# A change to a kernel

A Trainium2 kernel in Tile. Each change is traced through the code before it is run; then its result is given, and at the end why.

## The inputs

From the reference program:

~~~python
kernel_name = 'mk_conv_attn_hybrid_d2_conv_nhwc128_90e233'
def setup_inputs(seed: int = 0):
    np.random.seed(seed)
    _w = jnp.asarray
    def _rec_inputs():
        import jax
        import jax.numpy as jnp
        _gk = jax.random.key(seed)
        x = -0.0005207 + 1.001 * jax.random.normal(jax.random.fold_in(_gk, 1), (4, 32, 128, 128), jnp.float32)
        return x
    x = _rec_inputs()
    def _L0_conv_setup():
        import jax, jax.numpy as jnp
        import numpy as np
        R = 2
        key = jax.random.key(seed)
        k1, k2 = jax.random.split(key)
        x = jax.random.normal(k1, (4, 32, 128, 128), dtype=jnp.float32)
        gamma = jax.random.normal(k2, (1,), dtype=jnp.float32)
        return {'x': x, 'gamma': gamma}
    _L0_conv_all = _L0_conv_setup()
    _L0_conv_in = {k: v for k, v in _L0_conv_all.items() if k in ('gamma', )}
    del _L0_conv_all
    def _L1_attn_setup():
        import jax, jax.numpy as jnp
        import numpy as np
        B, N, D = (8, 8192, 128)
        H, KQ = (8, 64)
        key = jax.random.key(seed)
        k1, k2, k3, k4 = jax.random.split(key, 4)
        std = 0.02
        x = jax.random.normal(k1, (B, N, D), dtype=jnp.float32)
        Wk = jax.random.normal(k2, (H, KQ, D), dtype=jnp.float32) * std
        Wq = jax.random.normal(k3, (H, KQ, D), dtype=jnp.float32) * std
        Wv = jax.random.normal(k4, (H, D, D), dtype=jnp.float32) * std
        return {'x': x, 'Wk': Wk, 'Wq': Wq, 'Wv': Wv}
    _L1_attn_all = _L1_attn_setup()
    _L1_attn_in = {k: v for k, v in _L1_attn_all.items() if k in ('Wk', 'Wq', 'Wv', )}
    del _L1_attn_all
    def _L1_ffn_setup():
        import jax, jax.numpy as jnp
        import numpy as np
        B, N, D, C, E, K = (8, 8192, 128, 128, 8, 2)
        key = jax.random.key(seed)
        k0, k1, k2 = jax.random.split(key, 3)
        x = jax.random.normal(k0, (B, N, D), dtype=jnp.float32)
        router_w = jax.random.normal(k1, (D, E), dtype=jnp.float32) * 0.05
        router_b = jnp.zeros((E,), dtype=jnp.float32)
        expert_w = jax.random.normal(k2, (E, D, C), dtype=jnp.float32) * (1.0 / np.sqrt(D))
        expert_b = jnp.zeros((E, C), dtype=jnp.float32)
        return {'x': x, 'router_w': router_w, 'router_b': router_b, 'expert_w': expert_w, 'expert_b': expert_b}
    _L1_ffn_all = _L1_ffn_setup()
    _L1_ffn_in = {k: v for k, v in _L1_ffn_all.items() if k in ('router_w', 'router_b', 'expert_w', 'expert_b', )}
    del _L1_ffn_all
    return {
        "x": x,
        "L0_conv_gamma": _L0_conv_in["gamma"],
        "L1_attn_Wk": _L1_attn_in["Wk"],
        "L1_attn_Wq": _L1_attn_in["Wq"],
        "L1_attn_Wv": _L1_attn_in["Wv"],
        "L1_ffn_router_w": _L1_ffn_in["router_w"],
        "L1_ffn_router_b": _L1_ffn_in["router_b"],
        "L1_ffn_expert_w": _L1_ffn_in["expert_w"],
        "L1_ffn_expert_b": _L1_ffn_in["expert_b"],
    }
~~~

## The kernel

This version passes the check below. Parts that the changes do not touch are left out, as marked.

~~~python
from contextlib import ExitStack
from functools import partial
from itertools import chain
from types import SimpleNamespace
import concourse.bass as bass
import concourse.tile as tile
from concourse import mybir
from concourse.bass import ts
from concourse.masks import make_identity
# ... lines 10 to 15 stand in the diff
PSUM = bass.MemoryType.PSUM
@with_exitstack
def kernel_body(
    ctx: ExitStack,
    tc: tile.TileContext,
    x: bass.AP,
# ... lines 22 to 30 left out
):
    nc = tc.nc
    P = 128
    B, C, H, W = x.shape
    N = (H // 2) * (W // 2)
    NB = N // P
    CH = 512
    NCH = N // CH
    NJ = CH // P
    HW2 = W // 2
    KT = 32
    S = 32
# ... lines 43 to 49 stand in the diff
    opool = ctx.enter_context(tc.tile_pool(name="opool", bufs=NCH + 2))
    ppool = ctx.enter_context(tc.tile_pool(name="ppool", bufs=6))
    fpool = ctx.enter_context(tc.tile_pool(name="fpool", bufs=3))
# ... lines 53 to 63 stand in the diff
    make_identity(nc, ident)
    neg_half = const.tile([P, 1], F32, tag="neg_half", name="neg_half")
    nc.gpsimd.memset(neg_half, -0.5)
    rank = const.tile([P, 1, E], F32, tag="rank", name="rank")
    for e in range(E):
        nc.gpsimd.memset(rank[:, :, e : e + 1], float(E - e))
# ... lines 70 to 82 stand in the diff
            if at % gap == 0 and threads:
                live.append(threads.pop(0))
            for _ in range(2):
                live = [th for th in live if next(th, "end") != "end"]
                if not live and not threads:
                    return
                yield
    def idle(n):
# ... lines 91 to 98 stand in the diff
            if done in held:
                held.remove(done)
                evict(bank)
        held.append(done)
        return bank, done
    def load_weights():
# ... lines 105 to 121 stand in the diff
        yield from idle(2)
        for g in range(NH // 4):
            yield
            full = []
            for nm, all_heads in (("pa", at_sb), ("pv", wvx)):
                dst = all_heads[:, 4 * g : 4 * g + 4, :D]
                pa, done = hold(
# ... lines 129 to 145 left out
        pw, done = hold("pw", sums_done)
# ... lines 147 to 151 left out
        for h in range(2):
            half, dev = (w[:, 4 * h : 4 * h + 4, :] for w in (ew_sb, eb))
            def centre(pc, half=half, dev=dev):
                nc.vector.tensor_tensor(dev, dev, pc.rearrange("p (e d) -> p e d", d=D), ALU.subtract)
                nc.vector.scalar_tensor_tensor(half, dev, 1.0 / D, half, ALU.mult, ALU.add)
            yield
            pc, done = hold(f"pc_{h}", centre)
# ... lines 159 to 164 stand in the diff
        src = tokens(x, b)
        for s in range(2):
            for r1 in range(2):
# ... lines 168 to 174 stand in the diff
        st["qT"][2 * kc + 1] = qT[:, 1]
        yield
        yield
        yield from idle(1)
        def load_half(g, pt):
            nc.vector.tensor_copy(
# ... lines 181 to 183 left out
        for g in range(2):
            yield
            pt, done = hold(f"ptq_{b}_{kc}_{g}", partial(load_half, g))
# ... lines 187 to 199 left out
            sq = work.tile([P, NJ, P], F32, tag="sq", name=f"sq_{b}_{kc}_{s}", bufs=1)
# ... lines 201 to 214 left out
            qn = npool.tile([P, CH], F32, tag="qn", name=f"qn_{b}_{2 * kc + s}")
# ... lines 216 to 223 left out
    clock = [0]
# ... lines 225 to 231 left out
        due = [f for at, f in queued if at <= tick[0]]
# ... lines 233 to 236 left out
        pg = ps_g.tile([P, CH], F32, tag="pg", name=f"pg_{b}_{i}_{jc}")
# ... lines 238 to 256 left out
    def attend(b, st):
        qT, qn = st.setdefault("qT", {}), st.setdefault("qn", {})
        st["sums"] = sums = stat.tile([P, NB, NCH + 1], F32, tag="sums", name=f"sums_{b}")
# ... lines 260 to 262 left out
        for i in range(NCH):
# ... lines 264 to 269 left out
                    row["po"] = ps_o.tile([P, CH], F32, tag="po", name=f"po_{b}_{i}")
# ... lines 271 to 276 left out
                    nc.vector.tensor_copy(o, row["po"])
                    st["o"].append(o)
            def below(tiles, blks, i=i, values=values):
                def emptied(pt):
                    gd = ppool.tile([P, CH], F32, tag="pr", name=f"gd_{b}_{i}_{blks[0]}")
                    at = 0
# ... lines 283 to 289 left out
                pt, done = hold(f"ptd_{b}_{i}_{blks[0]}", emptied)
                at = 0
# ... lines 292 to 296 left out
            def move(F, i, jc):
                G = gpool.tile([P, 4, NJ, P], F32, tag="G", name=f"G_{b}_{i}_{jc}")
                for a in range(4):
                    for q in range(4):
                        nc.sync.dma_start(
                            G[ts(q, S), a].rearrange("p ib f -> p (ib f)"),
                            F[ts(a, S), q].rearrange("p ib j c -> p (ib j c)"),
                        )
# ... lines 305 to 315 stand in the diff
                    yield
                    tick[0] += 1
                    pe = ps_e.tile([P, CH], F32, tag="pe", name=f"pe_{b}_back_{j}")
                    nc.tensor.matmul(pe, qn[i][:, ts(j, P)], qn[jc], start=True, stop=True)
                    pr = ppool.tile([P, CH], F32, tag="pr", name=f"pr_{b}_back_{j}")
                    nc.scalar.activation(pr, pe, AF.Exp, accum_out=sums[:, NJ * i + j, jc : jc + 1])
# ... lines 322 to 330 left out
                for j in range(NJ):
# ... lines 332 to 337 left out
                    pr = ppool.tile([P, CH], F32, tag="pr", name=f"pr_{b}_{i}_{t}")
# ... lines 339 to 358 left out
            yield
    def layer1(b, st):
        alone = b == B - 1
        T = big1.tile([P, KT, D], F32, tag="T", name=f"T_{b}")
        xn = big1.tile([P, KT, D], F32, tag="xn", name=f"xn_{b}")
# ... lines 364 to 370 stand in the diff
            bs = stat.tile([P, 16, 6], F32, tag="bs", name=f"bs_{nm}_{b}_{r0}")[:, :nr]
            return bs, [partial(nc.vector.bn_stats, bs[:, j, :], T[:, r0 + j, :]) for j in range(nr)]
        def close_stats(nm, r0, nr, bs):
            rows = slice(r0, r0 + nr)
            rs, nb = ((rsa, nba) if nm == "a" else (rsf, nbf))
            rs, nb = rs[:, rows], nb[:, rows]
            sv = stat.tile([P, 16, 2], F32, tag="sv", name=f"sv_{nm}_{b}_{r0}")[:, :nr]
            nc.vector.tensor_tensor(sv, bs[:, :, 1:3], bs[:, :, 4:6], ALU.add)
            dm = stat.tile([P, 16, 1], F32, tag="dm", name=f"dm_{nm}_{b}_{r0}")[:, :nr]
            nc.vector.tensor_tensor(dm, bs[:, :, 1:2], bs[:, :, 4:5], ALU.subtract)
            nc.vector.scalar_tensor_tensor(dm, dm, 32.0, dm, ALU.mult, ALU.mult)
            nc.vector.tensor_tensor(dm, dm, sv[:, :, 1:2], ALU.add)
# ... lines 383 to 391 stand in the diff
        def transpose_rows(g):
            pt, done = hold(f"ptx_{b}_{g}", partial(keep_rows, g))
            for j in range(4):
                nc.tensor.transpose(pt[:, ts(j, P)], xn[:, 4 * g + j, :], ident)
            return done
        def keep_rows(g, pt):
# ... lines 398 to 410 stand in the diff
            if not gram_bank:
                gram_bank.append(ps_y.tile([P, CH], F32, tag="py", name=f"pgram_{b}"))
            for k in rows:
                nc.tensor.matmul(gram_bank[0][:, :D], xn[:, k, :], xn[:, k, :], start=(k == 0), stop=(k == KT - 1))
        def close_rows(kc):
# ... lines 416 to 421 stand in the diff
            wide = work.tile([P, NJ, 2, 64], F32, tag="grp", name=f"rdx_{b}_{kc}", bufs=2)
            for s in range(2):
                one = rd[:, ts(s, NJ)][:, :, None]
                nc.vector.tensor_scalar(wide[:, :, s], one.to_broadcast([P, NJ, 64]), gam, None, ALU.mult)
            df = work.tile([P, 8, HW2, 2], F32, tag="wide", name=f"df_{b}_{kc}")
            def divide(pb):
                for s in range(2):
                    own = slice(s * 64, s * 64 + 64)
                    o = st["o"][2 * kc + s]
                    for r2 in range(2):
                        rows = slice(r2 * 64, r2 * 64 + 64)
                        nc.vector.tensor_tensor(
                            df[own, :, :, r2],
                            o[rows].rearrange("p (k w) -> p k w", w=HW2),
                            pb[own].rearrange("p (k w) -> p k w", w=HW2),
                            ALU.mult,
                        )
            yield
            pb, done = hold(f"pbd_{b}_{kc}", divide)
            for j in range(NJ):
# ... lines 442 to 452 stand in the diff
                if j == 3:
                    yield
                    yield
            close_stats("a", 8 * kc, 8, bs)
            yield from idle(1 if late_rows else 2)
            k = 8 * kc
# ... lines 459 to 472 left out
            if alone and kc < 3:
                for g in (2 * kc, 2 * kc + 1):
                    yield
                    done = transpose_rows(g)
                    yield
                    done()
        def matrix(between=()):
            gram = work.tile([P, D], F32, tag="gram", name=f"gram_{b}", bufs=1)
            nc.vector.tensor_copy(gram, gram_bank[0][:, :D])
            nc.vector.reciprocal(sda, rsa)
            gv = work.tile([P, NH, D + E], F32, tag="wide", name=f"gv_{b}")
# ... lines 484 to 498 stand in the diff
            pm, done = hold(f"pm_{b}", lambda p: nc.vector.tensor_copy(matx[:, : D + E], p[:, : D + E]))
            for h in range(NH):
                nc.tensor.matmul(pm[:, : D + E], at_sb[:, h, :], gv[:, h, :], start=(h == 0), stop=(h == NH - 1))
            yield
            done()
        def attend_rows(u, j0, bank):
# ... lines 505 to 510 left out
        def router_rows(eng, r0, nr, la):
            sh = [P, nr, E]
            rows = slice(r0, r0 + nr)
# ... lines 514 to 517 left out
            eng.tensor_tensor(w1, w1, la[:, :, :E], ALU.add)
            yield
            eng.tensor_tensor(w2, nbf[:, rows].to_broadcast(sh), srw.to_broadcast(sh), ALU.mult)
            eng.tensor_tensor(w2, w2, rb_sb.to_broadcast(sh), ALU.add)
            eng.tensor_tensor(w1, w1, rsf[:, rows].to_broadcast(sh), ALU.mult)
            eng.tensor_tensor(lg[:, rows], w1, w2, ALU.add)
# ... lines 524 to 531 stand in the diff
            nc.scalar.activation(pr, pr, AF.Exp)
            yield
            nc.vector.scalar_tensor_tensor(o1, pr, 1.0, rank.to_broadcast(sh), ALU.is_equal, ALU.mult)
            nc.vector.tensor_reduce(ms, o1, AX.X, ALU.max)
            nc.vector.tensor_tensor(o1, o1, ms.to_broadcast(sh), ALU.is_equal)
            nc.vector.scalar_tensor_tensor(pr, o1, -2.0, pr, ALU.mult, ALU.add)
            yield
            nc.vector.tensor_reduce(mx, pr, AX.X, ALU.max)
            nc.vector.tensor_tensor(o2, pr, mx.to_broadcast(sh), ALU.is_equal)
            nc.vector.tensor_tensor(o2, o2, rank.to_broadcast(sh), ALU.mult)
            nc.vector.tensor_reduce(ms, o2, AX.X, ALU.max)
            yield
# ... lines 544 to 549 stand in the diff
        def add_rows(u, j0, la, pa):
            nj = min(3, 8 - j0)
            pr = pa[:, : nj * (D + 2 * E)].rearrange("p (j d) -> p j d", d=D + 2 * E)
            tg = T[:, 8 * u + j0 : 8 * u + j0 + nj, :]
            nc.vector.tensor_tensor(tg, tg, pr[:, :, :D], ALU.add)
            nc.vector.tensor_copy(la[:, j0 : j0 + nj, :], pr[:, :, D:])
        def transpose_tokens(g, alloc=psum_t):
            pt, done = hold(
                f"ptf_{b}_{g}",
                lambda p: nc.scalar.activation(xn[:, ts(g, 4), :], p.rearrange("p (j t) -> p j t", t=P), AF.Copy),
                alloc,
            )
            for j in range(4):
                nc.tensor.transpose(pt[:, ts(j, P)], xn[:, 4 * g + j, :], ident)
            return done
        def attention_rows(u):
            for g in (2 * u, 2 * u + 1):
                yield
                done = transpose_rows(g)
# ... lines 569 to 571 left out
            for j0 in range(0, 8, 3):
                yield
                pa, done = hold(f"pat_{b}_{u}_{j0}", partial(add_rows, u, j0, la))
# ... lines 575 to 579 left out
                stats[j]()
                if j == 3:
                    yield
                    yield
            logits = router_rows(nc.vector, 8 * u, 8, la)
# ... lines 585 to 614 stand in the diff
                    acc[:, k % 4, :], py[0][:, ts(e, D)], gate[:, k, e : e + 1],
                    T[:, k, :] if e == 0 else acc[:, k % 4, :], ALU.mult, ALU.add,
                )
        def scaled_rows(k, py, n=4):
            if k % 2 == 0:
                nm = f"tmp_{b}_{k // 2}"
                if n == 4:
                    tmps[k // 2] = work.tile([P, 2, n, D], F32, tag="wide", name=nm)
                else:
                    tmps[k // 2] = gpool.tile([P, 2, n, D], F32, tag="G", name=nm)
            for e in range(E - n, E):
                nc.scalar.activation(
                    tmps[k // 2][:, k % 2, e - E + n, :], py[e // 4][:, ts(e % 4, D)], AF.Copy,
                    scale=gate[:, k, e : e + 1],
                )
        def sum_rows(kk, n=4, eng=nc.gpsimd):
            tmp, rows = tmps[kk], accs[kk // 2][:, 2 * (kk % 2) : 2 * (kk % 2) + 2, :]
            eng.tensor_tensor(tmp[:, :, 0:2], tmp[:, :, 0:2], tmp[:, :, 2:4], ALU.add)
            eng.tensor_tensor(tmp[:, :, 0], tmp[:, :, 0], tmp[:, :, 1], ALU.add)
            if n == 5:
                eng.tensor_tensor(rows, rows, tmp[:, :, 4], ALU.add)
            eng.tensor_tensor(rows, rows, tmp[:, :, 0], ALU.add)
        def store(g):
            for s in range(2):
# ... lines 639 to 660 stand in the diff
            yield
            yield from idle(4)
        def all_parts():
            yield from load()
# ... lines 665 to 681 stand in the diff
            copies = {}
            for u in range(4):
                if u >= 2:
                    copies[u] = fpool.tile([P, 8, D + 2 * E], F32, tag="F", name=f"pac_{b}_{u}")
                for j0 in range(0, 8, 3):
# ... lines 687 to 713 left out
            def second_half():
# ... lines 715 to 733 left out
                    else:
                        gates = gates or route(1)
                        next(gates, None)
                    yield
                    transpose_tokens(g)()
# ... lines 739 to 745 stand in the diff
                if k < KT:
                    n = 5 if k < 16 else 4
# ... lines 748 to 755 stand in the diff
                    store(k // 4 - 1)
                if k >= 1:
# ... lines 758 to 813 stand in the diff
    "x",
    "L0_conv_gamma",
    "L1_attn_Wk",
    "L1_attn_Wq",
    "L1_attn_Wv",
# ... lines 819 to 824 left out
def kernel(**inputs):
# ... lines 826 to 832 left out
    for name in _INS:
        a = _np.ascontiguousarray(inputs[name])
        arrays[f"in_{name}_dram"] = a
        args.append(nc.dram_tensor(f"in_{name}_dram", a.shape, _mybir.dt.from_np(a.dtype), kind="ExternalInput").ap())
    for i, (shape, dtype) in enumerate(_OUTS):
        dt = _mybir.dt.from_np(_np.dtype(dtype))
        args.append(nc.dram_tensor(f"out_{i}_dram", shape, dt, kind="ExternalOutput").ap())
# ... lines 840 to 844 left out
~~~

## The check

Each version is built for the chip and then run in the instruction-level simulator with its race detector on. The run must end, and the outputs must be finite and agree with the reference within bounds. A version can fail by a data race, a semaphore race, a deadlock, NaN or inf, wrong values, a read of memory that it has not written, or a refusal by the build. The simulator fills memory that was never written with NaN and refuses most reads of bytes that still belong to an earlier tile. Tile gives a tile its slot at its first write; tiles of one tag take their slots in the order in which the code first writes them, while other ready work may be reordered; a deadlock over slots is found when the kernel is built. The race detector takes semaphore waits and drains, with what follows from them, as order. Queue order serves between TensorE's matmuls and transposes, except in the row-tile case below; on another engine it does not order a compute instruction's write after an earlier compute instruction's read, whatever the distance. It also counts as data races, when nothing orders them, two engines on one PSUM bank and 32-partition quadrant, reads included; two matmuls from different row tiles of one tiling mode into one bank and quadrant; and two Pool instructions in which different Q7 cores both read or both write the same 16 partitions, the cores being counted from each operand's start partition. A wait on an engine's compute instruction covers its earlier compute instructions. Most reads of SBUF or PSUM bytes last written under another tensor's name are refused, padding included.

## Change 1, to the kernel above

~~~diff
--- before.py
+++ after.py
@@ -10,6 +10,7 @@
 from concourse._compat import with_exitstack
 F32 = mybir.dt.float32
 BF16 = mybir.dt.bfloat16
+U32 = mybir.dt.uint32
 AF = mybir.ActivationFunctionType
 ALU = mybir.AluOpType
 AX = mybir.AxisListType
@@ -43,7 +44,7 @@
     NH, KQ, D = wk.shape
     E = router_w.shape[1]
     const = ctx.enter_context(tc.tile_pool(name="const", bufs=1))
-    xin = ctx.enter_context(tc.tile_pool(name="xin", bufs=2))
+    xin = ctx.enter_context(tc.tile_pool(name="xin", bufs=1))
     qpool = ctx.enter_context(tc.tile_pool(name="qpool", bufs=5))
     npool = ctx.enter_context(tc.tile_pool(name="npool", bufs=10))
     big1 = ctx.enter_context(tc.tile_pool(name="big1", bufs=1))
@@ -53,11 +54,12 @@
     gpool = ctx.enter_context(tc.tile_pool(name="gpool", bufs=3))
     work = ctx.enter_context(tc.tile_pool(name="work", bufs=2))
     stat = ctx.enter_context(tc.tile_pool(name="stat", bufs=2))
+    dram = ctx.enter_context(tc.tile_pool(name="dram", bufs=2, space=bass.MemoryType.DRAM))
     ps_e = ctx.enter_context(tc.tile_pool(name="ps_e", bufs=2, space=PSUM))
     ps_o = ctx.enter_context(tc.tile_pool(name="ps_o", bufs=1, space=PSUM))
     ps_g = ctx.enter_context(tc.tile_pool(name="ps_g", bufs=1, space=PSUM))
-    ps_t = ctx.enter_context(tc.tile_pool(name="ps_t", bufs=2, space=PSUM))
-    ps_y = ctx.enter_context(tc.tile_pool(name="ps_y", bufs=2, space=PSUM))
+    ps_t = ctx.enter_context(tc.tile_pool(name="ps_t", bufs=3, space=PSUM))
+    ps_y = ctx.enter_context(tc.tile_pool(name="ps_y", bufs=1, space=PSUM))
     def psum_t(name):
         return ps_t.tile([P, CH], F32, tag="pt", name=name)
     ident = const.tile([P, P], F32, tag="ident", name="ident")
@@ -70,13 +72,53 @@
     gam = const.tile([P, 1], F32, tag="gam", name="gam")
     rw_sb = const.tile([P, E], F32, tag="rw", name="rw_sb")
     rb_sb = const.tile([P, 1, E], F32, tag="rb", name="rb_sb")
-    ew_sb = const.tile([P, E, D], F32, tag="ew", name="ew_sb")
     at_sb = const.tile([P, NH, D], F32, tag="at", name="at_sb")
     wvx = const.tile([P, NH, D + E], F32, tag="wvx", name="wvx")
     matx = const.tile([P, D + 2 * E], F32, tag="matx", name="matx")
     srw = const.tile([P, 1, E], F32, tag="srw", name="srw")
+    TT = 2 * P
+    NT = 2 * KT * P // TT + E - 1
+    rank_below = const.tile([P, P], F32, tag="below", name="rank_below")
+    ones = const.tile([P, P], F32, tag="ones", name="ones")
+    upto = const.tile([P, E, E], F32, tag="upto", name="upto")
+    tiles_of = const.tile([P, 1, KT * P // TT], F32, tag="tiles_of", name="tiles_of")
+    tile_no = const.tile([P, NT, 1], F32, tag="tile_no", name="tile_no")
+    part_no = const.tile([P, 1], F32, tag="part_no", name="part_no")
+    table = dram.tile([E * D, D], F32, tag="table", name="table", bufs=1)
+    xs = dram.tile([NT * TT, D], F32, tag="xs", name="xs", bufs=1)
+    xs_made, xs_read = [], []
+    def wait_for(inst, others, why):
+        for other in others:
+            tc.add_manual_dep(
+                inst, other.name, mybir.DependencyInfo(mybir.DependencyClass.Sync, mybir.DependencyReason.DATA),
+                reason=why,
+            )
+    def setup_sorting():
+        def iota(dst, pattern, part=0):
+            nc.gpsimd.iota(
+                dst, pattern=pattern, base=0, channel_multiplier=part, allow_small_or_imprecise_dtypes=True
+            )
+        iota(rank_below, [[1, P]], part=-1)
+        nc.vector.tensor_scalar(rank_below, rank_below, 0.0, None, ALU.is_gt)
+        iota(upto, [[1, E], [-1, E]])
+        nc.vector.tensor_scalar(upto, upto, 0.0, None, ALU.is_ge)
+        iota(tiles_of[:, 0, :], [[TT, KT * P // TT]])
+        iota(tile_no[:, :, 0], [[1, NT]])
+        iota(part_no, [[0, 1]], part=1)
+        yield
+        yield
+        rows = x.rearrange("b c h w -> (b c h) w")
+        step = NT * TT // 8
+        for g in range(8):
+            inst = nc.scalar.dma_start(xs[ts(g, step), :], rows[ts(g, step), :])
+            xs_made.append(inst.ins)
+            yield
+            yield
+    def pinned(inst):
+        tc.keep_in_program_order(inst)
+        return inst
     def pow_neg_half(dst, src):
-        nc.gpsimd.tensor_tensor(dst, src, neg_half.to_broadcast(list(src.shape)), ALU.pow)
+        pinned(nc.gpsimd.tensor_tensor(dst, src, neg_half.to_broadcast(list(src.shape)), ALU.pow))
     def stagger(threads, gap):
         live = []
         for at in range(1 << 30):
@@ -91,8 +133,9 @@
         for _ in range(2 * n):
             yield
     held = []
+    banks = [3]
     def hold(name, evict, alloc=psum_t):
-        while len(held) > 1:
+        while len(held) >= banks[0]:
             held[0]()
         bank = alloc(name)
         def done():
@@ -105,17 +148,16 @@
         nc.scalar.dma_start(gam, gamma.partition_broadcast(P))
         nc.scalar.dma_start(rb_sb[:, 0, :], router_b.partition_broadcast(P))
         nc.scalar.dma_start(rw_sb, router_w)
+    def setup_weights():
+        raw = big1.tile([P, 4, NH, D], F32, tag="xn", name="raw_w")
+        wk_sb, wq_sb, wv_sb, ew_sb = raw[:KQ, 0], raw[:KQ, 1], raw[:, 2], raw[:, 3]
         nc.scalar.dma_start(ew_sb, expert_w.rearrange("e d c -> d e c"))
-    def setup_weights():
-        raw = big1.tile([P, 3, NH, D], F32, tag="xn", name="raw_w")
-        wk_sb, wq_sb, wv_sb = raw[:KQ, 0], raw[:KQ, 1], raw[:, 2]
         nc.scalar.dma_start(wk_sb, wk.rearrange("h k d -> k h d"))
         nc.scalar.dma_start(wq_sb, wq.rearrange("h k d -> k h d"))
         nc.scalar.dma_start(wv_sb, wv.rearrange("h e d -> e h d"))
         yield
         eb = work.tile([P, E, D], F32, tag="wide", name="eb")
         nc.scalar.dma_start(eb, expert_b.partition_broadcast(P))
-        ones = work.tile([P, P], F32, tag="sq", name="ones", bufs=1)
         nc.vector.memset(ones, 1.0)
         yield
         yield
@@ -159,6 +201,7 @@
             nc.tensor.matmul(pc, ones, half, start=True, stop=True)
             yield
             done()
+        nc.scalar.dma_start(table.rearrange("(e d) c -> d e c", e=E), ew_sb)
     def tokens(ap, b):
         return ap[b].rearrange("c (s k r) w -> s r c k w", s=2, r=2)
     def load_tokens(dst, b, k0, nk):
@@ -168,7 +211,12 @@
                 p0 = s * 64 + r1 * 32
                 nc.sync.dma_start(dst[p0 : p0 + 32], src[s, r1, :, k0 : k0 + nk, :])
     def prep(b, kc, st):
-        xx = xin.tile([P, 8, HW2, 2], F32, tag="xx", name=f"xx_{b}_{kc}")
+        if b == 0:
+            if kc == 0:
+                st["all"] = big1.tile([P, 4, 8, HW2, 2], F32, tag="T", name="xx_0")
+            xx = st["all"][:, kc]
+        else:
+            xx = xin.tile([P, 8, HW2, 2], F32, tag="xx", name=f"xx_{b}_{kc}")
         load_tokens(xx.rearrange("p k w r -> p k (w r)"), b, 8 * kc, 8)
         qT = qpool.tile([P, 2, NJ, P], F32, tag="qT", name=f"qT_{b}_{kc}")
         st.setdefault("qT", {})[2 * kc] = qT[:, 0]
@@ -305,11 +353,15 @@
                 late.append((clock[0] + LAG, transposed_share(b, st, i, jc, G)))
             def back(w, j, i=i):
                 if j == 0:
-                    row["back"] = ps_y.tile([P, CH], F32, tag="py", name=f"back_{b}")
+                    while len(held) > 1:
+                        held[0]()
+                    banks[0] = 2
+                    row["back"] = psum_t(f"back_{b}")
                 nc.tensor.matmul(row["back"], qT[i][:, j, :], w, start=(j == 0), stop=(j == NJ - 1))
                 if j == NJ - 1:
                     nc.vector.tensor_tensor(st["o"][i - 1], st["o"][i - 1], row["back"], ALU.add)
                     st["got"][i - 1] += 1
+                    banks[0] = 3
             for jc in order:
                 both = ending and jc == i - 1
                 for j in range(NJ if both else 0):
@@ -364,7 +416,10 @@
         rsa, nba, sda = (stat.tile([P, KT, 1], F32, tag=nm, name=f"{nm}_{b}", bufs=1) for nm in ("rsa", "nba", "sda"))
         rsf, nbf, nbo = (stat.tile([P, KT, 1], F32, tag=nm, name=f"{nm}_{b}", bufs=1) for nm in ("rsf", "nbf", "nbo"))
         lg = stat.tile([P, KT, E], F32, tag="lg", name=f"lg_{b}", bufs=1)
-        gate = stat.tile([P, KT, E], F32, tag="gate", name=f"gate_{b}", bufs=1)
+        first, second = (stat.tile([P, KT, E], F32, tag=nm, name=f"{nm}_{b}", bufs=1) for nm in ("first", "second"))
+        weight = stat.tile([P, 2, KT, 1], F32, tag="weight", name=f"weight_{b}")
+        gate = first
+        t2 = dram.tile([P, KT, D], F32, tag="t2", name=f"t2_{b}")
         keep = {}
         gram_bank = []
         def batch_stats(nm, r0, nr):
@@ -383,9 +438,9 @@
             nc.vector.tensor_scalar(dm, dm, 1.0 / D, 1e-5, ALU.mult, ALU.add)
             nc.vector.tensor_scalar(sv[:, :, 0:1], sv[:, :, 0:1], -0.5, None, ALU.mult)
             pow_neg_half(rs[:, :, 0], dm[:, :, 0])
-            nc.gpsimd.tensor_tensor(nb, sv[:, :, 0:1], rs, ALU.mult)
+            pinned(nc.gpsimd.tensor_tensor(nb, sv[:, :, 0:1], rs, ALU.mult))
             if nm == "f":
-                nc.gpsimd.tensor_scalar(nbo[:, rows], nb, 1.0, None, ALU.add)
+                pinned(nc.gpsimd.tensor_scalar(nbo[:, rows], nb, 1.0, None, ALU.add))
         def normalise(rows, rs, nb):
             for k in rows:
                 nc.scalar.activation(xn[:, k, :], T[:, k, :], AF.Identity, scale=rs[:, k, :], bias=nb[:, k, :])
@@ -398,13 +453,11 @@
             if not alone:
                 xnT = work.tile([P, CH], F32, tag="grp", name=f"xnT_{b}_{g}", bufs=2)
             else:
-                if g % 2 == 0:
-                    nm = f"xnT_{b}_{g}"
-                    if g < 4:
-                        keep["two"] = xin.tile([P, 2, CH], F32, tag="xx", name=nm)
-                    else:
-                        keep["two"] = qpool.tile([P, 2, CH], F32, tag="qT", name=nm)
-                xnT = keep["two"][:, g % 2]
+                nm = f"xnT_{b}_{g}"
+                if g in (0, 2, 6):
+                    pool, tag = (xin, "xx") if g == 0 else (qpool, "qT")
+                    keep["two"] = pool.tile([P, 2, CH], F32, tag=tag, name=nm)
+                xnT = npool.tile([P, CH], F32, tag="qn", name=nm) if g in (4, 5) else keep["two"][:, g % 2]
             nc.scalar.activation(xnT, pt, AF.Copy)
             keep[g] = xnT
         def gram_rows(rows):
@@ -416,6 +469,8 @@
             while len(st["o"]) < 2 * kc + 2 or any(st["got"][c] < NCH - 1 - c for c in (2 * kc, 2 * kc + 1)):
                 yield from idle(1)
             late_rows = alone and kc >= 2
+            while b > 0 and kc == 0 and not states[b - 1].get("sorted"):
+                yield from idle(1)
             den, rd = (stat.tile([P, 2 * NJ], F32, tag=nm, name=f"{nm}_{b}_{kc}") for nm in ("den", "rd"))
             nc.vector.tensor_reduce(den, st["sums"][:, ts(kc, 2 * NJ), :], AX.X, ALU.add)
             nc.vector.reciprocal(rd, den)
@@ -442,11 +497,11 @@
                 nc.tensor.transpose(pb[:, ts(j, P)], wide[:, j].rearrange("p s c -> p (s c)"), ident)
             yield
             done()
+            if not late_rows:
+                yield
+                yield
             tk = T[:, ts(kc, 8), :]
-            sums_of = nc.vector if late_rows else nc.gpsimd
-            sums_of.tensor_tensor(tk, tk, df.rearrange("p k w r -> p k (w r)"), ALU.add)
-            if not late_rows:
-                yield from idle(2)
+            nc.vector.tensor_tensor(tk, tk, df.rearrange("p k w r -> p k (w r)"), ALU.add)
             bs, stats = batch_stats("a", 8 * kc, 8)
             for j in range(8):
                 stats[j]()
@@ -484,15 +539,17 @@
             for h0 in range(0, NH, 3):
                 yield
                 nh = min(3, NH - h0)
-                py = ps_y.tile([P, CH], F32, tag="py", name=f"pgv_{b}_{h0}")
-                res = py[:, : nh * (D + E)]
-                nc.tensor.matmul(res, gram, wvx[:, h0 : h0 + nh].rearrange("p h e -> p (h e)"), start=True, stop=True)
-                yield
                 dst = gv[:, h0 : h0 + nh].rearrange("p h e -> p (h e)")
-                if h0 == 3:
-                    nc.scalar.activation(dst, res, AF.Copy)
-                else:
-                    nc.vector.tensor_copy(dst, res)
+                def copy(p, dst=dst, nh=nh, h0=h0):
+                    if h0 == 3:
+                        nc.scalar.activation(dst, p[:, : nh * (D + E)], AF.Copy)
+                    else:
+                        nc.vector.tensor_copy(dst, p[:, : nh * (D + E)])
+                py, done = hold(f"pgv_{b}_{h0}", copy)
+                rhs = wvx[:, h0 : h0 + nh].rearrange("p h e -> p (h e)")
+                nc.tensor.matmul(py[:, : nh * (D + E)], gram, rhs, start=True, stop=True)
+                yield
+                done()
             yield
             for f in between:
                 f()
@@ -524,8 +581,10 @@
         def route(h):
             sh = [P, KT // 2, E]
             rows = slice(h * KT // 2, (h + 1) * KT // 2)
-            mx, ms, dn = (stat.tile([P, KT // 2, 1], F32, tag=nm, name=f"{nm}_{b}_{h}") for nm in ("mx", "ms", "dn"))
-            pr, o1, o2 = (stat.tile(sh, F32, tag=nm, name=f"{nm}_{b}_{h}", bufs=1) for nm in ("prob", "oh1", "oh2"))
+            ms, dn = (stat.tile([P, KT // 2, 1], F32, tag=nm, name=f"{nm}_{b}_{h}") for nm in ("ms", "dn"))
+            pr = stat.tile(sh, F32, tag="prob", name=f"prob_{b}_{h}", bufs=1)
+            mx = weight[:, 1, rows]
+            o1, o2 = first[:, rows], second[:, rows]
             v = lg[:, rows]
             nc.vector.tensor_reduce(mx, v, AX.X, ALU.max)
             nc.vector.tensor_tensor(pr, v, mx.to_broadcast(sh), ALU.subtract)
@@ -544,6 +603,10 @@
             nc.vector.tensor_tensor(o2, o2, ms.to_broadcast(sh), ALU.is_equal)
             nc.vector.tensor_scalar(dn, mx, 1.0, None, ALU.add)
             nc.vector.reciprocal(dn, dn)
+            if not alone:
+                nc.vector.tensor_copy(weight[:, 0, rows], dn)
+                nc.vector.tensor_tensor(mx, mx, dn, ALU.mult)
+                return
             nc.vector.tensor_tensor(o2, o2, mx.to_broadcast(sh), ALU.mult)
             nc.vector.tensor_tensor(o1, o1, o2, ALU.add)
             nc.vector.tensor_tensor(gate[:, rows], o1, dn.to_broadcast(sh), ALU.mult)
@@ -585,30 +648,198 @@
             close_stats("f", 8 * u, 8, bs)
             next(logits)
             yield
+            nc.sync.dma_start(t2[:, ts(u, 8)], T[:, ts(u, 8), :])
             yield
             for g in (2 * u, 2 * u + 1):
                 normalise(range(4 * g, 4 * g + 4), rsf, nbo)
                 if g % 2:
                     for _ in logits:
                         pass
-                    if full:
-                        full.pop()()
-                yield
-                full = [transpose_tokens(g)]
-                yield
-                if g % 2:
-                    full.pop()()
+                yield
+                yield
             if u % 2:
                 for _ in route(u // 2):
                     yield
                     yield
+            yield
+            yield
+        def sorted_experts():
+            sh = [P, KT, E]
+            pad = KT // 2
+            def small(nm, shape):
+                return stat.tile(shape, F32, tag=nm, name=f"{nm}_{b}", bufs=1)
+            wide = work.tile([P, 2 * (pad + KT) + KT, E], F32, tag="wide", name=f"runs_{b}")
+            src, dst = wide[:, : pad + KT], wide[:, pad + KT : 2 * (pad + KT)]
+            for run in (src, dst):
+                nc.vector.memset(run[:, :pad], 0.0)
+            nc.vector.tensor_tensor(src[:, pad:], first, second, ALU.add)
+            shift = 1
+            while shift < KT:
+                nc.vector.tensor_tensor(dst[:, pad:], src[:, pad:], src[:, pad - shift : pad - shift + KT], ALU.add)
+                src, dst = dst, src
+                shift *= 2
+                if shift == 4:
+                    yield
+                    yield
+            yield
+            run = src[:, pad:]
+            counts, places = small("count", [P, 2, E]), small("at", [P, KT, 1])
+            pc, done = hold(f"pcnt_{b}", lambda p: nc.vector.tensor_copy(counts.rearrange("p n e -> p (n e)"), p[:, : 2 * E]))
+            nc.tensor.matmul(pc[:, :E], rank_below, run[:, KT - 1, :], start=True, stop=True)
+            nc.tensor.matmul(pc[:, E : 2 * E], ones, run[:, KT - 1, :], start=True, stop=True)
+            yield
+            done()
+            nk = KT * P // TT
+            full = wide[:, 2 * (pad + KT) :].rearrange("p k e -> p (k e)")[:, : E * nk].rearrange("p (e k) -> p e k", e=E)
+            count = counts[:, 1, :][:, :, None]
+            nc.vector.tensor_tensor(
+                full, count.to_broadcast([P, E, nk]), tiles_of.to_broadcast([P, E, nk]), ALU.is_gt
+            )
+            ntile = small("ntile", [P, 1, E])
+            nc.vector.tensor_reduce(ntile[:, 0, :], full, AX.X, ALU.add)
+            ends = small("ends", [P, E, E])
+            nc.vector.tensor_tensor(ends, upto, ntile.to_broadcast([P, E, E]), ALU.mult)
+            end = small("end", [P, 1, E])
+            nc.vector.tensor_reduce(end[:, 0, :], ends, AX.X, ALU.add)
+            base = small("base", [P, 1, E])
+            nc.vector.tensor_tensor(base, end, ntile, ALU.subtract)
+            nc.vector.tensor_scalar(base, base, float(TT), -1.0, ALU.mult, ALU.add)
+            nc.vector.tensor_tensor(base[:, 0, :], base[:, 0, :], counts[:, 0, :], ALU.add)
+            yield
+            yield
+            nc.vector.tensor_tensor(run, run, base.to_broadcast(sh), ALU.add)
+            place = stat.tile([P, 2, KT], U32, tag="place", name=f"place_{b}", bufs=1)
+            for n, oh in enumerate((first, second)):
+                nc.vector.tensor_tensor(oh, oh, run, ALU.mult)
+                nc.vector.tensor_reduce(places, oh, AX.X, ALU.add)
+                nc.vector.tensor_copy(place[:, n, :], places[:, :, 0])
+            yield
+            yield
+            owner = work.tile([P, NT, E], F32, tag="wide", name=f"owner_{b}")
+            nc.vector.tensor_tensor(owner, tile_no.to_broadcast([P, NT, E]), end.to_broadcast([P, NT, E]), ALU.is_ge)
+            wrow = small("wrow", [P, NT])
+            nc.vector.tensor_reduce(wrow, owner, AX.X, ALU.add)
+            nc.vector.tensor_scalar(wrow, wrow, E - 1.0, float(D), ALU.min, ALU.mult)
+            wrows = stat.tile([P, NT], U32, tag="wrows", name=f"wrows_{b}", bufs=1)
+            nc.vector.tensor_scalar(wrow, wrow, part_no, None, ALU.add)
+            nc.vector.tensor_copy(wrows, wrow)
+            ys = dram.tile([NT * TT, D], F32, tag="ys", name=f"ys_{b}")
+            def offset(ap):
+                return bass.IndirectOffsetOnAxis(ap=ap, axis=0)
+            scatters = []
+            for n in range(2 * KT):
+                k = n // 2
+                inst = nc.gpsimd.indirect_dma_start(xs, offset(place[:, n % 2, k : k + 1]), xn[:, k, :], None)
+                if not scatters:
+                    pinned(inst)
+                else:
+                    tc.declare_no_dep(inst.ins, group=f"scatter_{b}", reason="no two tokens have the same place")
+                tc.add_to_no_dep_group(f"scatter_{b}", inst.ins)
+                wait_for(inst.ins, xs_made + xs_read, "what is replaced was made and read before")
+                scatters.append(inst.ins)
+                if n % 5 in (1, 4):
+                    yield
+                    yield
+            xs_made[:], xs_read[:] = scatters, []
+            yield from idle(6)
+            buf = big1.tile([P, 8, 4, D], F32, tag="xn", name=f"ffn_{b}")
+            wts = {}
+            pairs = [(g, min(2, NT - 2 * g)) for g in range((NT + 1) // 2)]
+            def load(g, n):
+                at = slice(g * 2 * TT, g * 2 * TT + n * TT)
+                inst = nc.sync.dma_start(buf[:, g % 3, : 2 * n], xs[at, :].rearrange("(j p) d -> p j d", p=P))
+                wait_for(inst.ins, xs_made, "a tile holds tokens of any row")
+                xs_read.append(inst.ins)
+                wts[g] = work.tile([P, 2, D], F32, tag="wts", name=f"wt_{b}_{g}", bufs=3)
+                for i in range(n):
+                    t = 2 * g + i
+                    pinned(nc.gpsimd.indirect_dma_start(wts[g][:, i, :], None, table, offset(wrows[:, t : t + 1])))
+            def turn_rows(g, n):
+                pt, done = hold(
+                    f"pts_{b}_{g}",
+                    lambda p: nc.scalar.activation(
+                        buf[:, 3 + g % 2, : 2 * n], p[:, : 2 * n * P].rearrange("p (j t) -> p j t", t=P), AF.Copy
+                    ),
+                )
+                for j in range(2 * n):
+                    nc.tensor.transpose(pt[:, ts(j, P)], buf[:, g % 3, j, :], ident)
+                return done
+            def leave(g, n, p):
+                yt = buf[:, 5 + g % 2, : 2 * n]
+                nc.vector.tensor_copy(yt, p[:, : 2 * n * D].rearrange("p (j c) -> p j c", c=D))
+                at = slice(g * 2 * TT, g * 2 * TT + n * TT)
+                nc.sync.dma_start(ys[at, :].rearrange("(j p) d -> p j d", p=P), yt)
+            def apply(g, n):
+                py, done = hold(f"pys_{b}_{g}", partial(leave, g, n))
+                for j in range(2 * n):
+                    nc.tensor.matmul(
+                        py[:, ts(j, D)], buf[:, 3 + g % 2, j, :], wts[g][:, j // 2, :], start=True, stop=True
+                    )
+                return done
+            ready = []
+            for at in range(len(pairs) + 4):
+                if at < len(pairs):
+                    load(*pairs[at])
+                for done in ready:
+                    done()
+                ready = []
+                yield
+                if 0 <= at - 3 < len(pairs):
+                    ready.append(apply(*pairs[at - 3]))
+                if 0 <= at - 2 < len(pairs):
+                    ready.append(turn_rows(*pairs[at - 2]))
+                yield
+            for done in ready:
+                done()
+            st["sorted"] = True
+            yield from idle(2)
+            accs, bufs = {}, {}
+            def combine(n):
+                k, i = divmod(n, 2)
+                a = accs[k // 4]
+                nc.vector.scalar_tensor_tensor(
+                    a[:, k % 4, :], bufs[k // 4][:, i, k % 4, :], weight[:, i, k, :], a[:, k % 4, :], ALU.mult, ALU.add
+                )
+                if k % 4 == 3 and i == 1:
+                    after_steps.append((now[0] + 2, partial(put, k // 4)))
+            def put(g):
+                for s in range(2):
+                    for r1 in range(2):
+                        p0 = s * 64 + r1 * 32
+                        nc.sync.dma_start(dst_out[s, r1, :, ts(g, 4), :], accs[g][p0 : p0 + 32])
+            dst_out = tokens(out, b)
+            after_steps = []
+            now = [0]
+            def due():
+                now[0] += 1
+                for at, f in [q for q in after_steps if q[0] <= now[0]]:
+                    f()
+                after_steps[:] = [q for q in after_steps if q[0] > now[0]]
+            for n in range(2 * KT):
+                k, i = divmod(n, 2)
+                if k % 4 == 0 and i == 0:
+                    accs[k // 4] = work.tile([P, 4, D], F32, tag="acc", name=f"acc_{b}_{k // 4}", bufs=3)
+                    nc.sync.dma_start(accs[k // 4], t2[:, ts(k // 4, 4)])
+                    bufs[k // 4] = work.tile([P, 2, 4, D], F32, tag="wide", name=f"yb_{b}_{k // 4}")
+                pinned(
+                    nc.gpsimd.indirect_dma_start(bufs[k // 4][:, i, k % 4, :], None, ys, offset(place[:, i, k : k + 1]))
+                )
+                after_steps.append((now[0] + 3, partial(combine, n)))
+                if n % 5 in (1, 4):
+                    yield
+                    yield
+                    due()
+            while after_steps:
+                yield
+                yield
+                due()
             yield
             yield
         dst = tokens(out, b)
         accs, tmps = {}, {}
         def scaled_sums(k, py, n=4):
             if k % 4 == 0:
-                accs[k // 4] = work.tile([P, 4, D], F32, tag="acc", name=f"acc_{b}_{k // 4}", bufs=2)
+                accs[k // 4] = work.tile([P, 4, D], F32, tag="acc", name=f"acc_{b}_{k // 4}", bufs=3)
             acc = accs[k // 4]
             for e in range(n):
                 nc.vector.scalar_tensor_tensor(
@@ -639,22 +870,6 @@
                 for r1 in range(2):
                     p0 = s * 64 + r1 * 32
                     nc.sync.dma_start(dst[s, r1, :, ts(g, 4), :], accs[g][p0 : p0 + 32])
-        def product(k, h, bank):
-            nc.tensor.matmul(bank, xn[:, k, :], ew_sb[:, 4 * h : 4 * h + 4, :], start=True, stop=True)
-            return bank
-        def expert_rows():
-            for k in range(KT + 3):
-                if 1 <= k <= KT:
-                    scaled_sums(k - 1, full)
-                    scaled_rows(k - 1, full)
-                if k >= 2 and k % 2 == 0 and k <= KT:
-                    sum_rows(k // 2 - 1)
-                if k >= 6 and k % 4 == 2:
-                    store(k // 4 - 1)
-                yield
-                if k < KT:
-                    full = [product(k, h, ps_y.tile([P, CH], F32, tag="py", name=f"py_{b}_{k}_{h}")) for h in range(2)]
-                yield
         def load():
             load_tokens(T, b, 0, KT)
             yield
@@ -665,17 +880,22 @@
             yield from stagger([close_rows(kc) for kc in range(4)], 3)
             yield from matrix()
             yield from stagger([attention_rows(u) for u in range(4)], 4)
-            yield from expert_rows()
+            yield from sorted_experts()
         def first_parts():
             yield from load()
             yield from stagger([close_rows(kc) for kc in range(4)], 3)
         def last_parts():
             turn = [0]
             def bank(name):
-                pools = ((ps_e, "pe"), (ps_y, "py"), (ps_o, "po"), (ps_e, "pe"), (ps_y, "py"), (ps_g, "pg"))
-                pool, tag = pools[turn[0] % 6]
+                pools = ((ps_e, "pe"), (ps_y, "py"), (ps_o, "po"), (ps_e, "pe"), (ps_g, "pg"))
+                pool, tag = pools[turn[0] % 5]
                 turn[0] += 1
                 return pool.tile([P, CH], F32, tag=tag, name=name)
+            ew_sb = qpool.tile([P, E, D], F32, tag="qT", name="ew_sb")
+            nc.sync.dma_start(ew_sb, table.rearrange("(e d) c -> d e c", e=E))
+            def product(k, h, bank):
+                nc.tensor.matmul(bank, xn[:, k, :], ew_sb[:, 4 * h : 4 * h + 4, :], start=True, stop=True)
+                return bank
             for _ in matrix([lambda g=g: transpose_rows(g)() for g in (6, 7)]):
                 pass
             la = fpool.tile([P, KT, 2 * E], F32, tag="F", name=f"la_{b}")
@@ -739,7 +959,7 @@
                 for _ in gates:
                     yield
             rest = second_half()
-            products = [product(k, h, bank(f"py_{b}_{k}_{h}")) for k in range(3) for h in range(2)]
+            products = [product(k, h, bank(f"py_{b}_{k}_{h}")) for k in range(2) for h in range(2)]
             transpose_tokens(2)()
             transpose_tokens(3)()
             for k in range(KT + 4):
@@ -748,8 +968,8 @@
                     scaled_sums(k, products[:2], 8 - n)
                     scaled_rows(k, products[:2], n)
                     products = products[2:]
-                    if k + 3 < KT:
-                        products += [product(k + 3, h, bank(f"py_{b}_{k + 3}_{h}")) for h in range(2)]
+                    if k + 2 < KT:
+                        products += [product(k + 2, h, bank(f"py_{b}_{k + 2}_{h}")) for h in range(2)]
                 if 1 <= k <= KT and k % 2 == 0:
                     sum_rows(k // 2 - 1, 5 if k <= 16 else 4, nc.vector if k == KT else nc.gpsimd)
                 if k >= 5 and k % 4 == 1:
@@ -758,56 +978,58 @@
                     next(rest, None)
         return SimpleNamespace(all_parts=all_parts, first_parts=first_parts, last_parts=last_parts)
     states = [{} for _ in range(B)]
-    ENGINES = {getattr(mybir.EngineType, nm) for nm in ("PE", "DVE", "Activation", "SP", "Pool")}
-    NSTEPS = 87
+    ENGINES = {getattr(mybir.EngineType, nm) for nm in ("PE", "DVE", "Activation", "SP")}
+    PACE = 10
+    steady = []
     UNITS = 3 * NJ * NJ * NCH * (NCH - 1) // 2 + 5 * NJ * NCH
     first = prep(0, 0, states[0])
     next(first)
     load_weights()
     for _ in first:
         pass
-    carried = []
     ordered = ExitStack()
     ordered.enter_context(tc.manual_schedule(engines=ENGINES))
+    timed = []
     for b in range(B):
-        streams = list(carried)
-        carried = []
         if b == 0:
             for kc, begin, end in ((1, 0, 5), (2, 6, 20), (3, 25, 45)):
-                streams.append((prep(0, kc, states[0]), begin, end, 12))
-            streams.append((setup_weights(), 50, 64, 9))
-        else:
-            ends = 83 if b == B - 1 else 97
-            streams.append((layer1(b - 1, states[b - 1]).all_parts(), 3, ends, NSTEPS))
+                timed.append((prep(0, kc, states[0]), begin, end, 12))
+            timed.append((setup_weights(), 46, 58, 9))
+            timed.append((setup_sorting(), 58, 70, 9))
         if b + 1 < B:
             nxt = states[b + 1]
-            streams.append((prep(b + 1, 0, nxt), 66, 82, 12))
-            streams.append((prep(b + 1, 1, nxt), 83, 99, 12))
-            carried.append((prep(b + 1, 2, nxt), 2, 20, 12))
-            carried.append((prep(b + 1, 3, nxt), 30, 50, 12))
-        else:
-            streams.append(None)
-        done = [0] * len(streams)
+            timed.append((prep(b + 1, 0, nxt), 66, 82, 12))
+            timed.append((prep(b + 1, 1, nxt), 83, 99, 12))
+        done = [0] * len(timed)
         start = clock[0]
-        moved = []
+        closing = None
         for half, _ in enumerate(chain(attend(b, states[b]), finish() if b == B - 1 else ())):
             if half % 2 == 0:
                 t = 100 * (clock[0] - start) / UNITS
                 moved = []
-                for n, stream in enumerate(streams):
-                    if stream is None and t > 85:
-                        closing = layer1(b, states[b])
-                        stream = streams[n] = (closing.first_parts(), 85, 99, 60)
-                    if stream is not None:
-                        steps, begin, end, count = stream
-                        if t >= begin and done[n] * (end - begin) < (t - begin) * count:
-                            moved.append(steps)
-                            done[n] += 1
+                if closing is None and t > 84:
+                    closing = layer1(b, states[b])
+                    steady.append([closing.first_parts() if b == B - 1 else closing.all_parts(), clock[0]])
+                for n, (steps, begin, end, count) in enumerate(timed):
+                    if t >= begin and done[n] * (end - begin) < (t - begin) * count:
+                        moved.append(steps)
+                        done[n] += 1
+                for stream in steady:
+                    if clock[0] >= stream[1]:
+                        stream[1] = clock[0] + PACE
+                        moved.append(stream[0])
             for steps in moved:
                 next(steps, None)
-        for steps, *_ in streams:
+        for steps, *_ in timed:
             for _ in steps:
                 pass
+        timed = []
+        if b + 1 < B:
+            timed.append((prep(b + 1, 2, nxt), 2, 20, 12))
+            timed.append((prep(b + 1, 3, nxt), 30, 50, 12))
+    for steps, _ in steady:
+        for _ in steps:
+            pass
     closing.last_parts()
     ordered.close()
 _INS = [
~~~

### Trace

1. Hunks in order.
   - `U32` is added. Pool `xin` goes from 2 to 1 buffer.
   - PSUM: `ps_t` 2→3, `ps_y` 2→1. A DRAM pool is added.
   - `ew_sb` leaves `const`. New constants are `rank_below`, `ones`, `upto`, `tiles_of`, `tile_no`, `part_no`; new DRAM tiles are `table` and `xs`.
   - `setup_sorting`, `wait_for` and `pinned` are added. `hold` allows `banks[0]` open banks.
   - Raw weights widen to `[P,4,NH,D]` in tag `xn`. Batch 0 `xx` moves to tag `T`.
   - `back` uses `psum_t`. `first`/`second`/`weight` replace `gate`/`oh1`/`oh2`. `xnT` placement for the last batch changes.
   - `close_rows` gains a wait on `sorted`, and its token sum moves to VectorE. `matrix` uses `hold`.
   - `sorted_experts` replaces `expert_rows`. `last_parts` loads `ew_sb` from `table`.
   - The driver gets `timed` and `steady`, and Pool leaves `ENGINES`.

2. PSUM: 2+1+1+3+1 = 8 banks of 2 KiB, which is exactly the eight banks. `ps_y` now holds only `pgram`, and `last_parts` drops `py` from its rotation. Rotation slots: `pe` two, `po` one, `pg` one, with `pe` named twice in five turns. Two `k` in flight take four products: pe, po, pe, pg. The fifth turn is pe again, allocated only after `products = products[2:]` follows the reads of the oldest pair. The sequence for k=2 is turns 4 and 5 (pg is turn 4 by zero-based index; turn 3 is pe).

3. Correction to that list: the tuple is pe, py, po, pe, pg, so `py` remains. Turns are pe, py, po, pe, pg, pe, py, and so on. After the twelve `pat` turns, products 0..3 hold po, pe, pg, pe. After k=0 is read, the new pair takes py and po, the latter reusing product 0's slot, already read. The next pair is pe and pg, owned by products 1 and 2, both read by then. `pgram` was copied in `matrix` before. This closes on `products = products[2:]`.

4. Sizes. `NT = 2*32*128/256 + 7 = 39`; `NT*TT = 9984`; eight steps of 1248 rows. `x` as rows gives 4·32·128 = 16384, so the fill is in bounds and all of `xs` is finite before any read. Could eight experts need 40 tiles? The sum of ceilings is at most floor((8192+8·255)/256) = 39, so no.

5. Places. `rank_below[p,m] = (m-p > 0)`; as lhsT it sums partitions below m. `run` is the inclusive prefix in k, from shifts 1, 2, 4, 8, 16 with a 16-column zero pad on both buffers. Five swaps leave the result under `src`. The base is `(end-ntile)*256 - 1 + below`, so the first token lands at row 0 of its expert. `upto` is e−e' ≥ 0, hence `end` is cumulative. `full` needs E·16 = 128 columns of the 256 left. Values stay below 9984, exact in fp32 and safely cast to uint32.

6. Expert rows: `owner` counts `tile_no >= end`, capped at 7, times 128, plus `part_no`. `table` row e·128+d holds `ew[d,e]`, matching lhsT tokens and rhs weights. The bias folded into the weights works with `nbo`, as in the old product. Padding rows yield finite values that no `place` names.

7. Scatter order. Could the relaxed group leave a load early? Scatters write distinct rows; each waits on `xs_made + xs_read`, and each load runs `wait_for(inst.ins, xs_made, ...)` over all 64 scatters. The next batch's scatters wait on that batch's loads through `xs_read`. The Trainium skill's DMA page says only the full completion semaphore orders dependent DMAs, and repeated scatter indices lose a writer; synchronous dependencies and unique places answer both.

8. `route`: `mx = weight[:,1,rows]` is `[P,16,1]`. Non-last batches store dn and mx·dn and keep the one-hots. For the last batch, `gate = first` is written in place by a multiply over the same pattern. `combine` adds both weighted gathers to T's saved copy, `t2`.

9. Engine legality: iota on Pool into SBUF; gathers on Pool; PSUM read only by ScalarE and VectorE; DRAM stores and loads on SP or ACT without cast. Nothing unlawful shows.

10. `buf` has eight groups of 4·128 floats, 16 KiB, the size of `xn`. Loads rotate through 0..2, transposes 3..4, results 5..6. Load g is turned two trips later and applied three later; weights have three buffers. A later weight gather waits for its slot: at trip g+3, `load(g+3)` stands ahead of `apply(g)` in code. Does that deadlock? The gather is on Pool, which is outside `ENGINES`; TensorE's `apply(g)` needs only wts[g]. The gather waits and TensorE proceeds, so no cycle. The reuse of `buf` group 0 by SP's `load(g+3)` waits on transposes issued a trip earlier, also fine.

11. Tag `wide`, two slots. `yb_g` lives from n=8g until about three `due` calls after n=8g+7. `yb_2` is allocated at n=16 after due 6, which ran the last combine of `yb_0` (n=7, at 3+3). So the gathers alone cycle cleanly. Could `df` or `gv` of the next batch's stream fall between while both slots are held, with VectorE bound to program order? That would be a cycle. Later gaps exist: `yb_2` ends at due 12 and `yb_4` begins after due 13. The exact interleaving depends on `clock`, on left-out yields, and on the order of row 7, which are not printed.

12. Stream timing. UNITS = 1344+640 = 1984; at PACE 10 a batch gives at most about 198 moves. Batch b−1's stream is therefore still in its sorted loop when batch b's begins. `not states[b - 1].get("sorted")` holds only `kc == 0`; the other three depend on attention progress. If kc=1 ran ahead, `xn` slots or the `start=(k == 0)` order would suffer. A rough yield count puts `sorted` about 30 moves after the new stream starts, near the end of attention. The printed lines do not establish that either fault is reached.

13. Weighing: arithmetic, bounds, DMA waits and bank reuse close. The riskiest new access, the `xs` load after unordered scatters, closes on `wait_for(inst.ins, xs_made, ...)`. The open risk is a slot deadlock on `wide` or `xn` from stream interleaving, possible but not shown. The forecast is a pass, with deadlock as the main alternative.

Verdict before the run: it passes the check (chance of passing: 60 in 100).

### Result

The version deadlocked.

~~~text
DeadlockException: Deadlock detected!
Tile sums_3_9408 (needed by I-9409, InstMemset from kernel.py::308) is waiting for a slot of tag 'sums' of pool 'stat' (bufs=2); all of that tag's slots are held by sums_1_2383, sums_2_5810.
Tile df_1_0_5516 (needed by I-5544, InstTensorTensor from kernel.py::488) is waiting for a slot of tag 'wide' of pool 'work' (bufs=2); all of that tag's slots are held by yb_0_0_5399, yb_0_1_5483.
If the tiles on a line above must be live at the same time, raise bufs= for their tag or give some of them another tag.
  line 1062, in kernel: with _tile.TileContext(nc) as tc:
~~~

## Trying a fix

Step 11 found this fault: `df` can fall while the gathers hold both `wide` slots. Here df_1_0 needs one, at I-5544, while yb_0_0 and yb_0_1 hold the two. VectorE keeps code order, so that write waits for `combine` calls behind it. The `sums_3` line, with `sums_1` and `sums_2` holding, follows: batch 1's later `close_rows` reads stand behind too.

~~~diff
--- before.py
+++ after.py
@@ -470,6 +470,4 @@
                 yield from idle(1)
             late_rows = alone and kc >= 2
-            while b > 0 and kc == 0 and not states[b - 1].get("sorted"):
-                yield from idle(1)
             den, rd = (stat.tile([P, 2 * NJ], F32, tag=nm, name=f"{nm}_{b}_{kc}") for nm in ("den", "rd"))
             nc.vector.tensor_reduce(den, st["sums"][:, ts(kc, 2 * NJ), :], AX.X, ALU.add)
@@ -799,5 +797,5 @@
                 a = accs[k // 4]
                 nc.vector.scalar_tensor_tensor(
-                    a[:, k % 4, :], bufs[k // 4][:, i, k % 4, :], weight[:, i, k, :], a[:, k % 4, :], ALU.mult, ALU.add
+                    a[:, k % 4, :], bufs[k][:, i, :], weight[:, i, k, :], a[:, k % 4, :], ALU.mult, ALU.add
                 )
                 if k % 4 == 3 and i == 1:
@@ -821,9 +819,8 @@
                     accs[k // 4] = work.tile([P, 4, D], F32, tag="acc", name=f"acc_{b}_{k // 4}", bufs=3)
                     nc.sync.dma_start(accs[k // 4], t2[:, ts(k // 4, 4)])
-                    bufs[k // 4] = work.tile([P, 2, 4, D], F32, tag="wide", name=f"yb_{b}_{k // 4}")
-                pinned(
-                    nc.gpsimd.indirect_dma_start(bufs[k // 4][:, i, k % 4, :], None, ys, offset(place[:, i, k : k + 1]))
-                )
-                after_steps.append((now[0] + 3, partial(combine, n)))
+                if i == 0:
+                    bufs[k] = work.tile([P, 2, D], F32, tag="wts", name=f"yb_{b}_{k}", bufs=3)
+                pinned(nc.gpsimd.indirect_dma_start(bufs[k][:, i, :], None, ys, offset(place[:, i, k : k + 1])))
+                after_steps.append((now[0] + 2, partial(combine, n)))
                 if n % 5 in (1, 4):
                     yield
@@ -876,4 +873,6 @@
             yield
             yield from idle(4)
+            while b > 0 and not states[b - 1].get("sorted"):
+                yield from idle(1)
         def all_parts():
             yield from load()
~~~

Gathers leave `wide` for `wts`, idle after `apply` and with the same 1 KiB tiles, so no space is added. Three slots suffice: between index 2k-5 and gather 2k lie two `due` calls, and the lag becomes two. The `sorted` gate now precedes all four `close_rows`, so none overtakes the first. Remaining risk: a later batch's `close_rows` may come too late for `opool`, or the first fault hid a race or wrong value in the sorted path. Chance of passing: 62 in 100.

The patched version passed the check.

The run confirms that with these hunks together the deadlock is gone and the outputs agree. The patch cures the fault for the check: no `yb` tile is left in `wide`, so `gv` is clear too. The combine loop still overlaps the next batch, but gathers run less far ahead: six in three `wts` slots, where two `wide` slots took sixteen. The moved `sorted` gate was not tested alone, and the patched version was not run on a chip.

## Why change 1 failed

The deciding rule comes from the code and the message: a ring's tag must not be shared with a tile whose first write can fall, on an engine kept in program order, while the ring holds every slot and ahead of the reads that release one.

Before the change the driver kept the two users of the tag apart. `layer1(b - 1)` was drained at the end of batch b's turn, before the next batch's `all_parts` began. For the last batch, pacing ended the old stream at 83 and started `first_parts` at 85.

On a chip. The build stops while the instructions are being ordered, so no program exists and nothing reaches a chip.

The trace in hindsight. Step 11 asked exactly the right question, then left it open with "Later gaps exist" and by pointing at unseen interleaving. It placed the first gap rightly, between due 12 and `yb_4`, but did not measure the span before it, and step 13 forecast a pass all the same. With yields at `n % 5 in (1, 4)`, `yb_0_1` starts at n=8. `yb_0_2` starts at n=16, after due 6 at n=14, with no yield between. `yb_0_3` starts at n=24, after due 9 at n=21, again with no yield between. So from n=8 until due 12 at n=29 another stream never finds a free slot; the first gap is the single pair of yields at n=31. That a new stream can enter there was printed: `sorted` is set ahead of the loop.

Before the run, the exact arrival of `df_1_0` needs the left-out clock lines; the numbers in the message put it inside that span.

Step 12 also miscounts: `5 * NJ * NCH` is 5·4·8 = 160, not 640, so `UNITS` is 1504 and a batch gives at most about 150 moves, of which about 24 remain after t = 84. Its estimate that `sorted` comes about 30 moves after the new stream starts is therefore too late: `yb_0_1_5483` was made before `sums_2_5810`, so the combine loop had begun before batch 1's attention ended.

Step 12's second suspicion, that `kc=1` might run ahead of the gate, is not shown by the message, and the patched version closes it together with the slot fault. The slot counts of steps 2 and 3 hold after their correction.

To carry over. When two generator streams may interleave and share a tag, list every point where one holds all slots across a yield, and check whether the other stream's first write can fall there on an engine kept in program order. A gate flag set before the last user of the tag does not protect that tag.
